# A change to a kernel

A Trainium2 kernel in raw Bass. Each change is traced through the code before it is run; then its result is given, and at the end why.

## The inputs

From the reference program:

~~~python
kernel_name = 'mk_decoder_postln_d1_seqx_r8_a6f1b9'
~~~

The reference program's inputs, by name, type and shape:

~~~text
x: float32 [4, 256, 512]
ctx_4096: float32 [4, 64, 512]
mask_1x1xSxS2_ff0: float32 [1, 1, 256, 64]
L0_attn_qkv_w: float32 [512, 1536]
L0_attn_qkv_b: float32 [1536]
L0_attn_out_w: float32 [512, 512]
L0_attn_out_b: float32 [512]
L0_xattn_q_proj_w: float32 [4096, 512]
L0_xattn_k_proj_w: float32 [1024, 512]
L0_xattn_v_proj_w: float32 [1024, 512]
L0_xattn_o_proj_w: float32 [512, 4096]
L0_xattn_q_norm_w: float32 [128]
L0_xattn_k_norm_w: float32 [128]
L0_ffn_gate_w: float32 [8, 512]
L0_ffn_base_w: float32 [512, 512]
L0_ffn_base_b: float32 [512]
L0_ffn_lora_A: float32 [8, 16, 512]
L0_ffn_lora_B: float32 [8, 512, 16]
~~~

## The kernel

This version passes the check below. Parts that the changes do not touch are left out, as marked.

~~~python
from contextlib import ExitStack
import concourse.bass as bass
from concourse import mybir
ALU = mybir.AluOpType
ACT = mybir.ActivationFunctionType
AX = mybir.AxisListType
F32 = mybir.dt.float32
F32R = mybir.dt.float32r
BF16 = mybir.dt.bfloat16
P = 128
B, SEQ, E = 4, 256, 512
NT = B * SEQ // P
KC = E // P
H, D = 32, 16
HQ = H // 4
NI = B * HQ
XH, XG, XD, XS = 32, 8, 128, 64
XR = XH // XG
NE, R = 8, 16
EPS = 1e-5
MASK_VAL = -66504.0
MASK_A, MASK_B = -1632.0, 163.0
KB = 1024
PASSES = ((0, 0), (0, 1), (1, 0))
assert MASK_A * MASK_B == 4 * MASK_VAL
def decoder_layer(nc, xT, x, ctxT, mask, wqkv, qkvb, wout, outb, wqT, wkT, wvT, woT, qn, kn,
                  gateT, baseT, baseb, loraAT, loraB, rope, ident, causal, order, out):
    with ExitStack() as ctx:
        base_at = 16512
        def at(name, kb, shape, dt):
            return nc.alloc_sbuf_tensor_at(name, shape, dt, offset=base_at + int(kb * KB))
        def sem(name):
            return ctx.enter_context(nc.semaphore(name))
        ps = ctx.enter_context(nc.psum_tensor("ps", [P, 8, 512], F32))
# ... lines 35 to 60 left out
        xs = at("xs", 132, [P, 2, 2, KC, P], F32R)
        qraw = at("qraw", 96, [P, 2, 512], F32)
        qrot = at("qrot", 100, [P, 2, 512], F32)
        qkvbs = at("qkvbs", 104, [P, 3, 512], F32)
        causf = at("causf", 118, [P, P], F32)
        qk = at("qk", 142, [P, NI, 2, 2, 64], F32)
        vx = at("vx", 174, [P, NI, 2, 4, D], F32)
        att = at("att", 191, [P, NI, 2, 64], F32)
        sb = at("sb", 104, [P, 2, 2, 4, SEQ], F32)
        pts = at("pts", 120, [P, 2, 512], F32)
        pack = at("pack", 84, [P, 2, 2, 4, 64], F32)
        qkt = at("qkt", 128, [P, 2, 2, SEQ], F32R)
        vst = at("vst", 140, [P, 2, 2, 4, 2 * D], F32)
        ot = at("ot", 138, [P, SEQ], F32)
        woraw = at("woraw", 72, [P, KC, 512], F32)
        wos = at("wos", 88, [P, 2, KC, 512], F32R)
        aT = at("aT", 80, [P, 2, 2, KC, P], F32R)
        attc = at("attc", 124, [P, 2, E], F32)
        x1c = at("x1c", 108, [P, 2, E], F32)
        ro = at("ro", 112, [P, 2, E], F32)
        xres = at("xres", 132, [P, 2, E], F32)
        yacc = at("yacc", 24, [P, NT, E], F32)
        x1T = at("x1T", 40, [P, 2, KC, B * SEQ], F32R)
        wqs = at("wqs", 72, [P, XR, 2, KC, P], F32R)
        wxs = at("wxs", 88, [P, XR, 2, E], F32R)
        vwa = at("vwa", 104, [P, 2, 2, 2, E], F32R)
        vwb = at("vwb", 191, [P, 2, 2, 2, E], F32R)
        pT = at("pT", 120, [P, 2, 2, 8, P], F32R)
        vsp = at("vsp", 136, [P, 2, B * XS], F32R)
        nrow = at("nrow", 138, [P, SEQ], F32)
        qT = at("qT", 142, [P, 2, B * SEQ], F32)
        sq = at("sq", 150, [P, 2, B * SEQ], F32)
        wqraw = at("wqraw", 158, [P, XR, KC, P], F32)
        wxraw = at("wxraw", 166, [P, XR, E], F32)
# ... lines 95 to 100 left out
        x2c = at("x2c", 142, [P, 2, E], F32)
        x2T = at("x2T", 40, [P, 2, KC, B * SEQ], F32R)
        lowm = at("lowm", 191, [P, NT, P], F32)
        lowT = at("lowT", 195, [P, NT, P], F32)
# ... lines 105 to 123 left out
        qkv_mm, qkv_free, rope_step, rope_done = map(sem, ("qkv_mm", "qkv_free", "rope_step", "rope_done"))
        pack_hi, packed, tr_q, tr_k, qt_ready, kt_ready = map(
            sem, ("pack_hi", "packed", "tr_q", "tr_k", "qt_ready", "kt_ready"))
        s_mm, s_max, s_free, s_exp = map(sem, ("s_mm", "s_max", "s_free", "s_exp"))
        v_ready, pt_mm, pt_sb, pts_free, ot_sb, ob_mm, o_rec, o_norm = map(
            sem, ("v_ready", "pt_mm", "pt_sb", "pts_free", "ot_sb", "ob_mm", "o_rec", "o_norm"))
# ... lines 130 to 145 left out
        NCONST = 10
        def over(ap, n):
            return ap.unsqueeze(len(ap.shape)).broadcast_to([*ap.shape, n])
        def heads(ap, n):
            return ap.rearrange("p (a b) -> p a b", a=n)
        def pt_bank(j):
            return (6, 0)[j % 2]
        def vws(b):
            return (vwa, vwb)[b // 2][:, b % 2]
        def f_bank(t):
            return (t + NT // 2) % NT if isinstance(t, int) else t - NT // 2
        def y_bank(c):
            return (7, 4)[c]
        block = ctx.enter_context(nc.Block())
        @block.sync
        def _(sp):
# ... lines 162 to 177 left out
                        sp.dma_start(xraw[:, s], xT[s]).then_inc(d_x[s], 16)
            with sp.Fori(1, NT // 2) as u:
                for s in range(2):
                    sp.wait_ge(x_lo, 2 * u + s - 1)
                    sp.wait_ge(x_hi, 2 * u + s - 1)
                    sp.dma_start(xraw[:, s], xT[2 * u + s]).then_inc(d_x[s], 16)
            sp.wait_ge(w_lo, 3)
            sp.wait_ge(w_hi, 3)
            sp.dma_start(woraw[:], wout.rearrange("(k p) n -> p k n", p=P)).then_inc(d_wo, 16)
            sp.wait_ge(qkv_mm, 3 * NT)
            for s in range(2):
                sp.dma_start(xres[:, s], x[s]).then_inc(d_xres[s], 16)
            sp.wait_ge(packed, 2 * NI)
            for j in range(XR):
                sp.dma_start(wqraw[:, j], wqT[j]).then_inc(d_wq[j], 16)
            for j in range(XR):
                sp.dma_start(wxraw[:, j], woT[j]).then_inc(d_wx[j], 16)
            with sp.Fori(1, NT // 2) as u:
                for s in range(2):
                    sp.wait_ge(o_sum, 2 * u + s - 1)
                    sp.dma_start(xres[:, s], x[2 * u + s]).then_inc(d_xres[s], 16)
            sp.wait_ge(a_copy, NT)
            sp.dma_start(garaw[:, :, 0:NE], gateT).then_inc(d_f, 16)
            sp.dma_start(garaw[:, :, NE:], loraAT).then_inc(d_f, 16)
            sp.dma_start(lbs[:], loraB).then_inc(d_f, 16)
            def wq_load(g, j):
                sp.wait_ge(wq_lo, XR * g + j - (XR - 1))
                sp.wait_ge(wq_hi, XR * g + j - (XR - 1))
                sp.dma_start(wqraw[:, j], wqT[XR * g + j]).then_inc(d_wq[j], 16)
            def wx_load(g, j):
                sp.wait_ge(wx_lo, XR * g + j - (XR - 1))
                sp.wait_ge(wx_hi, XR * g + j - (XR - 1))
                sp.dma_start(wxraw[:, j], woT[XR * g + j]).then_inc(d_wx[j], 16)
# ... lines 211 to 230 left out
        def _(pool):
            def minus(hi, lo, raw):
                return nc.gpsimd.tensor_tensor(lo, raw, hi.bitcast(F32), ALU.subtract)
# ... lines 234 to 247 left out
            def w_low(n):
                pool.wait_ge(d_w[n], 16)
                pool.wait_ge(w_hi, n + 1)
                minus(ws[:, 0, n], ws[:, 1, n], wraw[:, n]).then_inc(w_lo, 1)
# ... lines 252 to 266 left out
            nc.gpsimd.memset(pack[:, 1, 1, :, 3 * D], MASK_B).then_inc(pack_hi, 1)
            nc.gpsimd.memset(vst[:], 1.0).then_inc(v_ready, 1)
            pool.wait_ge(consts_ready, 4)
            pool.wait_ge(pack_hi, 1)
            pool.wait_ge(v_ready, 1)
            def pack_qk(i):
                pool.wait_ge(tr_k, i + 1)
                for a in range(2):
                    nat = qk[:, i, :, a, :].rearrange("p c (j d) -> p c j d", j=4)
                    hi = pack[:, a, :, :, 0:D]
                    hi2 = pack[:, a, :, :, (1 + a) * D:(2 + a) * D]
                    lo = pack[:, a, :, :, (2 - a) * D:(3 - a) * D]
                    nc.gpsimd.tensor_copy(hi.bitcast(F32R), nat).then_inc(pack_hi, 1)
                    nc.gpsimd.tensor_copy(hi2.bitcast(F32R), nat).then_inc(pack_hi, 1)
                    pool.wait_ge(pack_hi, 4 * i + 2 * a + 3)
                    pool.sem_inc(pool_passed, 1)
                    nc.gpsimd.tensor_tensor(lo, nat, hi, ALU.subtract).then_inc(packed, 1)
            def v_copy(i, par):
                nc.gpsimd.tensor_copy(vst[:, par, :, :, 0:D], vx[:, i]).then_inc(v_ready, 1)
            pool.wait_ge(rope_done, 2 * 2 + 1)
            pack_qk(0)
            v_copy(0, 0)
            pack_qk(1)
            pool.wait_ge(rope_done, 2 * NT + 1)
            with pool.Fori(1, NI // 2) as u:
                for par in range(2):
                    i = 2 * u + par
                    pack_qk(i)
                    pool.wait_ge(pts_free, 4 * i - 6)
                    v_copy(i - 1, 1 - par)
            pool.wait_ge(pts_free, 4 * NI - 6)
            v_copy(NI - 1, 1)
            def wq_low(h, j):
                pool.wait_ge(wq_hi, h + 1)
                minus(wqs[:, j, 0], wqs[:, j, 1], wqraw[:, j]).then_inc(wq_lo, 1)
            pool.wait_ge(wo_hi, 1)
            minus(wos[:, 0], wos[:, 1], woraw[:]).then_inc(wo_lo, 1)
            wq_low(0, 0)
            wq_low(1, 1)
            with pool.Fori(0, NT // 2) as u:
                for s in range(2):
                    pool.wait_ge(d_xres[s], 16 * u + 16)
                    nc.gpsimd.tensor_tensor(xres[:, s], xres[:, s], outbs[:], ALU.add).then_inc(o_res, 1)
                    pool.wait_ge(o_ve, 2 * u + s + 1)
                    nc.gpsimd.tensor_tensor(small[:, 64 + s:65 + s], small[:, 62 + s:63 + s], mhalf[:, 0:1],
                                            ALU.pow).then_inc(o_rstd, 1)
            def prob_of(j):
                return prob[:, j // 2, :, j % 2, :]
            def query_rms(h):
                pool.wait_ge(n_sb, h + 1)
                nc.gpsimd.tensor_tensor(small[:, 80:88], small[:, 72:80], mhalf[:], ALU.pow).then_inc(n_r, 1)
            def add_mask(h, j):
                p = prob_of(j)
                m = maskx[:].unsqueeze(1).broadcast_to([P, B, 2, XS])
                pool.wait_ge(p_scaled, h + 1)
                nc.gpsimd.tensor_tensor(p.rearrange("p (b c) k -> p b c k", b=B),
                                        p.rearrange("p (b c) k -> p b c k", b=B), m, ALU.add).then_inc(p_masked, 1)
            def less_max(h, j):
                pool.wait_ge(p_max, h + 1)
                nc.gpsimd.tensor_tensor(prob_of(j), prob_of(j), over(small[:, 88:96], XS),
                                        ALU.subtract).then_inc(p_sub, 1)
            def over_sum(h, j):
                pool.wait_ge(p_rec, h + 1)
                nc.gpsimd.tensor_tensor(prob_of(j), prob_of(j), over(small[:, 104:112], XS),
                                        ALU.mult).then_inc(p_norm, 1)
            def wx_low(h, j):
                pool.wait_ge(wx_hi, h + 1)
                minus(wxs[:, j, 0], wxs[:, j, 1], wxraw[:, j]).then_inc(wx_lo, 1)
            def finish(g, more):
                h = XR * g + 3
                less_max(h, 3)
                wx_low(h, 3)
                over_sum(h, 3)
                if more:
                    wq_low(h + 4, 3)
            def attend(g, more):
                h = XR * g
                if more:
# ... lines 345 to 379 left out
            def layer2(t, s):
                pool.wait_ge(f_ve, t + 1)
                nc.gpsimd.tensor_tensor(small[:, 162 + s:163 + s], small[:, 160 + s:161 + s], mhalf[:, 0:1],
                                        ALU.pow).then_inc(f_rstd, 1)
                pool.wait_ge(f_x2, t + 1)
                nc.gpsimd.tensor_tensor(yacc[:, t], x2c[:, s], basebs[:], ALU.add).then_inc(f_bias, 1)
# ... lines 386 to 398 left out
        def _(act):
            def copy(dst, src):
                return nc.scalar.activation(dst, src, ACT.Copy)
            act.sem_inc(q_free, 2)
            act.sem_inc(g_sb, 2)
            for u in range(4):
                act.wait_ge(k_mm, u + 1)
                for g in range(4):
                    act.wait_ge(k_sq, 4 * u + g)
                    nc.scalar.activation(junk[:], ps[:, u, g * XD:(g + 1) * XD], ACT.Square,
                                         accum_out=small[:, 4 * u + g:4 * u + g + 1]).then_inc(k_sq, 1)
            act.wait_ge(dve_consts, 1)
            for u in range(4):
                act.wait_ge(k_tr, u + 1)
                n, t = u // 2, u % 2
                nc.scalar.activation(KTx[:, 4 * n:4 * n + 4, t * P:(t + 1) * P], heads(ps[:, 4 + u % 2, :], 4),
                                     ACT.Copy, scale=wqk[:, 0:1]).then_inc(k_done, 1)
            def q_out(i):
                act.wait_ge(tr_q, i + 1)
                copy(qkt[:, 0].rearrange("p a b -> p (a b)"), ps[:, 0, :]).then_inc(qt_ready, 1)
            def k_out(i):
                act.wait_ge(tr_k, i + 2)
                copy(qkt[:, 1].rearrange("p a b -> p (a b)"), ps[:, 1, :]).then_inc(kt_ready, 1)
            def exps(i, par, c):
                act.wait_ge(s_free, 2 * i + c + 3)
                nc.scalar.activation(sb[:, par, c], sb[:, par, c], ACT.Exp, scale=0.25).then_inc(s_exp, 1)
            def pt_out(i, exp_next, k_next):
                for f in range(4):
                    act.wait_ge(pt_mm, 4 * i + f + 1)
                    act.wait_ge(pts_free, 4 * i + f + 1)
                    copy(pts[:, f % 2], ps[:, pt_bank(f), :]).then_inc(pt_sb, 1)
                    if f == 1 and k_next:
                        k_out(i + 2)
                    if f == 1 and exp_next is not None:
                        exps(i + 1, exp_next, 0)
            def ot_out(i, first=False):
                act.wait_ge(pts_free, 4 * i + 6)
                if not first:
                    act.wait_ge(ob_mm, i)
                copy(ot[:], ps[:, 7, 0:SEQ]).then_inc(ot_sb, 1)
            def a_copies(u, s):
                act.wait_ge(o_norm, HQ * (u + 1))
                copy(heads(attc[:, s], HQ), att[:, bass.ds(u * HQ, HQ), s, :]).then_inc(a_copy, 1)
            def a_parts(u, s):
                t = 2 * u + s
                act.wait_ge(a_tr, t + 1)
                copy(aT[:, s, 0], heads(ps[:, 2 + s, :], 4)).then_inc(a_hi, 1)
            def x1_parts(u, s):
                t = 2 * u + s
                act.wait_ge(x1_tr, t + 1)
                copy(x1T[:, 0, :, bass.ds(t * P, P)], heads(ps[:, 6 + s, :], 4)).then_inc(x1_hi, 1)
                copy(yacc[:, t], x1c[:, s]).then_inc(y_init, 1)
            act.sem_inc(y_init, 2)
            q_out(0)
            k_out(0)
            q_out(1)
            k_out(1)
            exps(0, 0, 0)
            exps(0, 0, 1)
            q_out(2)
            pt_out(0, 1, True)
            exps(1, 1, 1)
            ot_out(0, True)
            with act.Fori(1, NI // 2 - 1) as u:
                for par in range(2):
                    i = 2 * u + par
                    q_out(i + 1)
                    pt_out(i - 1, par, True)
                    exps(i, par, 1)
                    ot_out(i - 1)
            for i in (NI - 2, NI - 1):
                if i < NI - 1:
                    q_out(i + 1)
                pt_out(i - 1, i % 2, i < NI - 1)
                exps(i, i % 2, 1)
                ot_out(i - 1)
                a_copies(0, i % 2)
            pt_out(NI - 1, None, False)
            a_parts(0, 0)
            ot_out(NI - 1)
            act.wait_ge(a_tr, 1)
            a_copies(1, 0)
# ... lines 481 to 497 left out
            def q_parts(g, j, nh):
                act.wait_ge(q_mm, 8 * g + 2 * j + nh + 1)
                sl = slice(nh * 512, nh * 512 + 512)
                nc.scalar.activation(sq[:, j % 2, sl], ps[:, nh, :], ACT.Square)
                copy(qT[:, j % 2, sl], ps[:, nh, :]).then_inc(q_free, 1)
            def xt_high(g, k):
                act.wait_ge(xt_mm, 4 * g + k + 1)
                copy(pT[:, 0, k // 2, 4 * (k % 2):4 * (k % 2) + 4, :], heads(ps[:, 4, :], 4)).then_inc(xt_hi, 1)
            def norm_row(g, j):
                act.wait_ge(n_mm, XR * g + j + 1)
                copy(nrow[:], ps[:, 3, 0:SEQ]).then_inc(n_row, 1)
            def vw_high(g, n):
                act.wait_ge(vw_mm, 8 * g + n + 2)
                pair, head = n // 4, n % 4
                for d in range(2):
                    last = copy(vws(2 * pair + d)[XS * (head % 2):XS * (head % 2 + 1), 0, head // 2, :],
                                ps[XS * d:XS * (d + 1), 5 + n % 2, :])
                last.then_inc(vw_hi, 1)
            def exp_of(g, j):
                act.wait_ge(p_sub, XR * g + j + 1)
                p = prob[:, j // 2, :, j % 2, :]
                nc.scalar.activation(p, p, ACT.Exp).then_inc(p_exp, 1)
            def z_high(g):
                act.wait_ge(vw_mm, 8 * g + 1)
                copy(vsp[:, 0], VTx[:, g, :]).then_inc(z_hi, 1)
            def group(g, one, two):
                for n in range(2):
# ... lines 525 to 565 left out
            def last_projection(g):
# ... lines 567 to 575 left out
                act.wait_ge(d_f, 64)
                copy(gas[:, 0], garaw[:]).then_inc(b_hi, 1)
                for n in range(4, 8):
                    vw_high(g, n)
                act.wait_ge(q_mm, 8 * XG)
                copy(bases[:, 0], baseraw[:]).then_inc(b_hi, 1)
            group(0, True, False)
            with act.Fori(1, XG) as g:
                group(g, True, True)
            last_projection(XG - 1)
            def x2_parts(t, s):
                act.wait_ge(f_tr, t + 1)
                copy(x2T[:, 0, :, bass.ds(t * P, P)], heads(ps[:, s, :], 4)).then_inc(f_hi, 1)
            def gates_out(t, s):
                act.wait_ge(g_mm, t + 1)
                copy(gl[:, t], ps[:, 2 + s, 0:NE + P]).then_inc(g_sb, 1)
            x2_parts(0, 0)
            x2_parts(1, 1)
# ... lines 594 to 601 left out
            for n in range(2):
                act.wait_ge(l_tr, n + 1)
                copy(lowT[:, 4 * n:4 * n + 4], heads(ps[:, 2 + n, :], 4)).then_inc(l_sb, 1)
            def sum_out(t, s):
                act.wait_ge(l_mm, t + 1)
                act.wait_ge(h_out, t + 1)
                copy(fo[:, s], ps[:, f_bank(t), :]).then_inc(h_sum, 1)
            for t in range(NT // 2):
                sum_out(t, t % 2)
# ... lines 611 to 614 left out
        def _(dve):
            tt = nc.vector.tensor_tensor
            def high(hi, raw):
                return nc.vector.tensor_copy(hi, raw)
            def stats(src, at6, at2, step, n):
                nc.vector.bn_stats(small[:, at6:at6 + 6], src).then_inc(step, 1)
                dve.wait_ge(step, n + 1)
                dve.sem_inc(dve_passed, 1)
                nc.vector.bn_aggr(small[:, at2:at2 + 2], small[:, at6:at6 + 6]).then_inc(step, 1)
                dve.wait_ge(step, n + 2)
# ... lines 625 to 633 left out
            def kv_high(n):
                dve.wait_ge(d_kv[n], 16)
                high(kvs[:, n % 2, 0], kvraw[:, n]).then_inc(kv_hi, 1)
            def key_ms(u):
                dve.wait_ge(k_sq, 4 * u + 4)
                nc.vector.tensor_scalar(small[:, 16 + 4 * u:20 + 4 * u], small[:, 4 * u:4 * u + 4], 1.0 / XD, EPS,
                                        ALU.mult, ALU.add).then_inc(k_ms, 1)
            def key_scale(u):
                dve.wait_ge(k_r, u + 1)
                tt(heads(knat[:, u], 4), heads(ps[:, u, :], 4), over(small[:, 32 + 4 * u:36 + 4 * u], XD),
                   ALU.mult).then_inc(k_nat, 1)
            def kv_low(n):
                dve.wait_ge(kv_hi, n + 1)
                dve.wait_ge(kv_lo, n)
                tt(kvs[:, n % 2, 1], kvraw[:, n], kvs[:, n % 2, 0].bitcast(F32), ALU.subtract).then_inc(kv_lo, 1)
            def value_out(v):
                dve.wait_ge(v_mm, v + 1)
                nc.vector.tensor_copy(VTx[:, 2 * v:2 * v + 2], heads(ps[:, 6 + v % 2, :], 2)).then_inc(v_done, 1)
            def w_high(n):
                dve.wait_ge(d_w[n], 16)
                high(ws[:, 0, n], wraw[:, n]).then_inc(w_hi, 1)
            def x_high(u, s):
                dve.wait_ge(d_x[s], 16 * u + 16)
                high(xs[:, s, 0], xraw[:, s]).then_inc(x_hi, 1)
# ... lines 658 to 688 left out
            dve.wait_ge(kv_lo, 4)
            def project(u, s, more):
                t = 2 * u + s
                dve.wait_ge(rope_done, 2 * t + 1)
                for n in range(2):
                    dve.wait_ge(qkv_mm, 3 * t + n + 1)
                    tt(qraw[:, n], ps[:, 3 * s + n, :], qkvbs[:, n], ALU.add).then_inc(qkv_free, 1)
                dve.wait_ge(qkv_mm, 3 * t + 3)
                tt(vx[:, bass.ds(u * HQ, HQ), s, :, 0:D],
                   ps[:, 3 * s + 2, :].rearrange("p (a j d) -> p a j d", a=HQ, j=4),
# ... lines 699 to 702 left out
                for a in range(2):
                    half = slice((1 - a) * D // 2, (2 - a) * D // 2)
                    own = slice(a * D // 2, (a + 1) * D // 2)
                    sin = ropes[:, s, 1, own].unsqueeze(1).broadcast_to([P, 2 * H, D // 2])
                    tt(rot[:, :, own], raw[:, :, half], sin, ALU.mult).then_inc(rope_step, 1)
                dve.wait_ge(rope_step, 4 * t + 2)
                for n in range(2):
# ... lines 710 to 724 left out
            def top_of(c):
                return heads(small[:, 112 + 4 * c:116 + 4 * c], 2)
            def scores_of(c):
                return ps[:, 2 + 2 * c:4 + 2 * c, :].rearrange("p r (j k) -> p r j k", j=2)
            def score_max(i, c):
                dve.wait_ge(s_mm, 2 * i + c + 1)
                nc.vector.tensor_reduce(top_of(c), scores_of(c), AX.X, ALU.max).then_inc(s_max, 1)
            def less_max(i, par, c):
                dve.wait_ge(s_max, 2 * i + c + 1)
                tt(sb[:, par, c].rearrange("p (j r) k -> p r j k", r=2), scores_of(c), over(top_of(c), SEQ),
                   ALU.subtract).then_inc(s_free, 1)
            out_of = ps[:, 7, SEQ:].rearrange("p (h d) -> p h d", d=2 * D)
            def sum_over(i):
                dve.wait_ge(ob_mm, i + 1)
                nc.vector.reciprocal(small[:, 120:128], out_of[:, :, D]).then_inc(o_rec, 1)
            def norm_out(i):
                dve.wait_ge(o_rec, i + 1)
                tt(att[:, i].rearrange("p c (j d) -> p (c j) d", d=D), out_of[:, :, 0:D], over(small[:, 120:128], D),
                   ALU.mult).then_inc(o_norm, 1)
            def quad(i, par, norm=True):
                score_max(i, 0)
                less_max(i, par, 0)
                if norm:
                    sum_over(i - 2)
                    norm_out(i - 2)
                score_max(i, 1)
                less_max(i, par, 1)
# ... lines 752 to 762 left out
            def wq_high(g, j):
                dve.wait_ge(d_wq[j], 16 * g + 16)
                high(wqs[:, j, 0], wqraw[:, j]).then_inc(wq_hi, 1)
# ... lines 766 to 769 left out
            def a_low(t, s):
                dve.wait_ge(a_hi, t + 1)
                tt(aT[:, s, 1], heads(ps[:, 2 + s, :], 4), aT[:, s, 0].bitcast(F32), ALU.subtract).then_inc(a_lo, 1)
            def x1_low(t, s):
                dve.wait_ge(x1_hi, t + 1)
                own = bass.ds(t * P, P)
                tt(x1T[:, 1, :, own], heads(ps[:, 6 + s, :], 4), x1T[:, 0, :, own].bitcast(F32),
                   ALU.subtract).then_inc(x1_free, 1)
            def layer1(t, s):
                dve.wait_ge(o_mm, t + 1)
                dve.wait_ge(o_res, t + 1)
                tt(ro[:, s], ps[:, 4 + s, :], xres[:, s], ALU.add).then_inc(o_sum, 1)
                dve.wait_ge(o_sum, t + 1)
                stats(ro[:, s], 128 + 6 * s, 140 + 2 * s, o_stat, 2 * t)
                nc.vector.tensor_scalar(small[:, 62 + s:63 + s], small[:, 141 + 2 * s:142 + 2 * s], EPS, None,
                                        ALU.add).then_inc(o_ve, 1)
                dve.wait_ge(o_rstd, t + 1)
                dve.wait_ge(y_init, t + 1)
                nc.vector.tensor_scalar(x1c[:, s], ro[:, s], small[:, 140 + 2 * s:141 + 2 * s],
                                        small[:, 64 + s:65 + s], ALU.subtract, ALU.mult).then_inc(x1_done, 1)
# ... lines 790 to 804 left out
            def wx_high(g, j):
                dve.wait_ge(d_wx[j], 16 * g + 16)
                high(wxs[:, j, 0], wxraw[:, j]).then_inc(wx_hi, 1)
            def mean_square(g, j):
                dve.wait_ge(n_tr, XR * g + j + 1)
                sums = ps[:, 3, SEQ:].rearrange("p (c b e) -> p b c e", c=2, b=B)[:, :, :, 0]
                nc.vector.tensor_scalar(small[:, 72:80].rearrange("p (b c) -> p b c", b=B), sums, 1.0 / XD, EPS,
                                        ALU.mult, ALU.add).then_inc(n_sb, 1)
            def scores_out(g, j):
                dve.wait_ge(sx_mm, XR * g + j + 1)
                dve.wait_ge(n_r, XR * g + j + 1)
                tt(prob[:, j // 2, :, j % 2, :], heads(ps[:, 2, :], 8), over(small[:, 80:88], XS), ALU.mult
                   ).then_inc(p_scaled, 1)
            def row_max(g, j):
                dve.wait_ge(p_masked, XR * g + j + 1)
                nc.vector.tensor_reduce(small[:, 88:96], prob[:, j // 2, :, j % 2, :], AX.X, ALU.max
                                        ).then_inc(p_max, 1)
            def row_sum(g, j):
                dve.wait_ge(p_exp, XR * g + j + 1)
                nc.vector.tensor_reduce(small[:, 96:104], prob[:, j // 2, :, j % 2, :], AX.X, ALU.add
                                        ).then_inc(p_sum, 1)
                dve.wait_ge(p_sum, XR * g + j + 1)
                nc.vector.reciprocal(small[:, 104:112], small[:, 96:104]).then_inc(p_rec, 1)
            def xt_low(g, k):
                dve.wait_ge(xt_hi, 4 * g + k + 1)
                own = slice(4 * (k % 2), 4 * (k % 2) + 4)
                tt(pT[:, 1, k // 2, own, :], heads(ps[:, 4, :], 4), pT[:, 0, k // 2, own, :].bitcast(F32),
                   ALU.subtract).then_inc(xt_lo, 1)
            def vw_low(g, n):
                dve.wait_ge(vw_hi, 8 * g + n + 1)
                pair, head = n // 4, n % 4
                for d in range(2):
                    own = slice(XS * (head % 2), XS * (head % 2 + 1))
                    last = tt(vws(2 * pair + d)[own, 1, head // 2, :], ps[XS * d:XS * (d + 1), 5 + n % 2, :],
                              vws(2 * pair + d)[own, 0, head // 2, :].bitcast(F32), ALU.subtract)
                last.then_inc(vw_free, 1)
            def y_sum(g, b, c):
                dve.wait_ge(y_mm, 8 * g + 2 * b + c + 1)
                tt(yacc[:, 2 * b + c], ps[:, y_bank(c), :], yacc[:, 2 * b + c], ALU.add).then_inc(y_add, 1)
            def next_wq(g, j):
                dve.wait_ge(q_mm, 8 * g + 2 * j + 2)
                wq_high(g + 1, j)
            def group(g, one, two, more):
                if two:
                    xt_low(g - 1, 0)
# ... lines 850 to 931 left out
            def layer2a(t, s):
                dve.wait_ge(y_add, 8 * (XG - 1) + t + 3)
                stats(yacc[:, t], 144 + 6 * s, 156 + 2 * s, f_stat, 2 * t)
                nc.vector.tensor_scalar(small[:, 160 + s:161 + s], small[:, 157 + 2 * s:158 + 2 * s], EPS, None,
                                        ALU.add).then_inc(f_ve, 1)
            def layer2b(t, s, first=False):
                dve.wait_ge(f_rstd, t + 1)
                if not first:
                    dve.wait_ge(f_bias, t - 1)
                nc.vector.tensor_scalar(x2c[:, s], yacc[:, t], small[:, 156 + 2 * s:157 + 2 * s],
                                        small[:, 162 + s:163 + s], ALU.subtract, ALU.mult).then_inc(f_x2, 1)
            def x2_low(t, s):
                dve.wait_ge(f_hi, t + 1)
                own = bass.ds(t * P, P)
                tt(x2T[:, 1, :, own], heads(ps[:, s, :], 4), x2T[:, 0, :, own].bitcast(F32), ALU.subtract
                   ).then_inc(f_lo, 1)
# ... lines 948 to 984 left out
            def then(ins):
                ins.then_inc(r_step, 1)
                steps[0] += 1
                dve.wait_ge(r_step, steps[0])
# ... lines 989 to 1013 left out
            def layer3a(t, s):
                dve.wait_ge(h_sum, t + 1)
                stats(fo[:, s], 168 + 6 * s, 184 + 2 * s, h_stat, 2 * t)
                nc.vector.tensor_scalar(small[:, 180 + s:181 + s], small[:, 185 + 2 * s:186 + 2 * s], EPS, None,
                                        ALU.add).then_inc(h_ve, 1)
            def layer3b(u, s, first=False):
                dve.wait_ge(h_rstd, 2 * u + s + 1)
                if not first:
                    dve.wait_ge(d_out[s], 16 * u)
                nc.vector.tensor_scalar(fout[:, s], fo[:, s], small[:, 184 + 2 * s:185 + 2 * s],
                                        small[:, 182 + s:183 + s], ALU.subtract, ALU.mult).then_inc(h_out, 1)
            layer3a(0, 0)
            layer3a(1, 1)
            layer3b(0, 0, True)
            layer3a(2, 0)
            layer3b(0, 1, True)
            layer3a(3, 1)
            layer3b(1, 0)
# ... lines 1032 to 1038 left out
        def _(pe):
            mm = nc.tensor.matmul
            def product(dst, left, right):
                n = [(k, a, b) for k in range(KC) for a, b in PASSES]
                for at_, (k, a, b) in enumerate(n):
                    last = mm(dst, left(a, k), right(b, k), start=at_ == 0, stop=at_ == len(n) - 1)
                return last
            def turn(dst, src):
                return nc.tensor.transpose(dst, src, identf[:])
            pe.sem_inc(pts_free, 2)
            pe.sem_inc(tr_k, 1)
            pe.sem_inc(vw_mm, 1)
            pe.wait_ge(ctx_lo, 1)
            for n in range(2):
                pe.wait_ge(kv_lo, n + 1)
                for t in range(2):
                    product(ps[:, 2 * n + t, :], lambda a, k: ctxs[:, a, k, t * P:(t + 1) * P],
                            lambda b, k: kvs[:, n, b, k, :]).then_inc(k_mm, 1)
            for v in range(4):
# ... lines 1058 to 1060 left out
                for g in range(2):
                    own = slice((2 * (v % 2) + g) * XD, (2 * (v % 2) + g + 1) * XD)
                    last = product(ps[:, 6 + v % 2, g * B * XS:(g + 1) * B * XS],
                                   lambda a, k: kvs[:, v // 2, a, k, own], lambda b, k: ctxs[:, b, k, :])
                last.then_inc(v_mm, 1)
            pe.wait_ge(d_const, 16 * NCONST)
# ... lines 1067 to 1074 left out
            with pe.Fori(0, NT // 2) as u:
                for s in range(2):
                    t = 2 * u + s
                    pe.wait_ge(x_lo, t + 1)
                    for n in range(3):
                        pe.wait_ge(w_lo, n + 1)
                        pe.wait_ge(qkv_free, 3 * t + n + 1)
                        product(ps[:, 3 * s + n, :], lambda a, k: xs[:, s, a, k, :],
                                lambda b, k: ws[:, b, n, k, :]).then_inc(qkv_mm, 1)
            def turn_att(t, s):
                pe.wait_ge(a_copy, t + 1)
                for k in range(KC):
                    last = turn(ps[:, 2 + s, k * P:(k + 1) * P], attc[:, s, k * P:(k + 1) * P])
                last.then_inc(a_tr, 1)
            def out_product(t, s):
                pe.wait_ge(a_lo, t + 1)
                product(ps[:, 4 + s, :], lambda a, k: aT[:, s, a, k, :], lambda b, k: wos[:, b, k, :]
                        ).then_inc(o_mm, 1)
            def turn_x1(t, s):
                pe.wait_ge(x1_done, t + 1)
                pe.wait_ge(x1_free, t + 1)
                for k in range(KC):
                    last = turn(ps[:, 6 + s, k * P:(k + 1) * P], x1c[:, s, k * P:(k + 1) * P])
                last.then_inc(x1_tr, 1)
            def turn_qk(i):
                pe.wait_ge(packed, 2 * i + 2)
                for a, done in ((0, tr_q), (1, tr_k)):
                    for p in range(2):
                        for c in range(2):
                            last = turn(ps[:, a, (2 * p + c) * P:(2 * p + c + 1) * P],
                                        pack[:, a, c, 2 * p:2 * p + 2, :].rearrange("p j d -> p (j d)"))
                    last.then_inc(done, 1)
            def scores(i, c):
                pe.wait_ge(qt_ready, i + 1)
                pe.wait_ge(kt_ready, i + 1)
                pe.wait_ge(s_free, 2 * i + c + 1)
                for j in range(4):
                    own = slice(64 * (j % 2), 64 * (j % 2) + 3 * D + 1)
                    mm(ps[:, 2 + 2 * c + j % 2, (j // 2) * SEQ:(j // 2 + 1) * SEQ],
                       qkt[own, 0, j // 2, c * P:(c + 1) * P], qkt[own, 1, j // 2, :], start=j < 2, stop=False)
                for r in range(2):
                    last = mm(heads(ps[:, 2 + 2 * c + r, :], 2)[:, :, c * P:(c + 1) * P], diagb[:],
                              causb[:].unsqueeze(1).broadcast_to([P, 2, P]), start=False, stop=True)
                last.then_inc(s_mm, 1)
            def values(i, par, first=False, last_two=False):
                def pv(j):
                    pe.wait_ge(pt_sb, 4 * i + j + 1)
                    for kc in range(2):
                        last = mm(ps[32 * j:32 * j + 2 * D, 7, 0:SEQ], vst[:, par, kc, j, :],
                                  pts[:, j % 2, kc * SEQ:(kc + 1) * SEQ], start=kc == 0, stop=kc == 1)
                    last.then_inc(pts_free, 1)
                pe.wait_ge(s_exp, 2 * i + 2)
                for j in range(4):
                    if j == 1:
                        pe.wait_ge(qt_ready, NI if last_two else i + 3)
                    elif j:
                        pe.wait_ge(pt_sb, 4 * i + j - 1)
                    for kc in range(2):
                        for c in range(2):
                            last = turn(ps[:, pt_bank(j), (2 * kc + c) * P:(2 * kc + c + 1) * P],
                                        sb[:, par, c, j, kc * P:(kc + 1) * P])
                    last.then_inc(pt_mm, 1)
                    if j == 1:
                        pe.wait_ge(v_ready, i + 2)
                        if not first:
                            pe.wait_ge(o_norm, i)
                    if j == 3 and not last_two:
                        scores(i + 2, 0)
                    if j:
                        pv(j - 1)
                pv(3)
            def turn_out(i):
                pe.wait_ge(ot_sb, i + 1)
                for c in range(2):
                    last = turn(ps[:, 7, SEQ + c * P:SEQ + (c + 1) * P], ot[:, c * P:(c + 1) * P])
                last.then_inc(ob_mm, 1)
            pe.wait_ge(qkv_free, 3 * NT + 3)
            turn_qk(0)
            pe.wait_ge(qkv_free, 3 * NT + 6)
            scores(0, 0)
            scores(0, 1)
            turn_qk(1)
            scores(1, 0)
            scores(1, 1)
            turn_qk(2)
            values(0, 0, True)
            with pe.Fori(1, NI // 2 - 1) as u:
                for par in range(2):
                    i = 2 * u + par
                    scores(i, 1)
                    turn_qk(i + 1)
                    turn_out(i - 2)
                    values(i - 1, 1 - par)
            scores(NI - 2, 1)
            turn_qk(NI - 1)
            turn_out(NI - 4)
            values(NI - 3, 1)
            scores(NI - 1, 1)
            turn_out(NI - 3)
            values(NI - 2, 0, last_two=True)
            turn_out(NI - 2)
            turn_att(0, 0)
            turn_att(1, 1)
            values(NI - 1, 1, last_two=True)
            def queries(g, j, nh):
                pe.wait_ge(wq_lo, XR * g + j + 1)
                pe.wait_ge(q_free, 8 * g + 2 * j + nh + 1)
                product(ps[:, nh, :], lambda a, k: wqs[:, j, a, k, :],
                        lambda b, k: x1T[:, b, k, nh * 512:(nh + 1) * 512]).then_inc(q_mm, 1)
            pe.wait_ge(wo_lo, 1)
            out_product(0, 0)
            turn_out(NI - 1)
            with pe.Fori(1, NT // 2) as u:
                turn_att(2 * u, 0)
# ... lines 1189 to 1198 left out
            def norms_scores(g, j):
# ... lines 1200 to 1202 left out
                for b in range(B):
                    last = mm(ps[32 * b:32 * (b + 1), 3, 0:SEQ], ones[:], sq[:, j % 2, b * SEQ:(b + 1) * SEQ],
                              start=True, stop=True)
                last.then_inc(n_mm, 1)
                for t in range(NT):
                    last = mm(ps[:, 2, t * XS:(t + 1) * XS], qT[:, j % 2, t * P:(t + 1) * P],
                              KTx[:, g, t // 2 * XS:(t // 2 + 1) * XS], start=True, stop=True)
                last.then_inc(sx_mm, 1)
                pe.wait_ge(n_row, h + 1)
                for c in range(2):
                    last = turn(ps[:, 3, SEQ + c * P:SEQ + (c + 1) * P], nrow[:, c * P:(c + 1) * P])
                last.then_inc(n_tr, 1)
            def turn_probs(g, k):
                pe.wait_ge(p_norm, XR * g + 2 * (k // 2) + 2)
                pe.wait_ge(xt_lo, 4 * g + k + 1)
                if k == 0:
                    pe.wait_ge(y_add, 8 * g + 2)
                for q in range(4):
                    t = 4 * (k % 2) + q
                    last = turn(ps[:, 4, q * P:(q + 1) * P],
                                prob[:, k // 2, t].rearrange("p h k -> p (h k)"))
                last.then_inc(xt_mm, 1)
            def values_out(g, n):
                pe.wait_ge(z_lo, g + 1)
                pe.wait_ge(wx_lo, XR * g + n % 4 + 1)
                pe.wait_ge(vw_free, 8 * g + n + 1)
                for i, (a, w) in enumerate(PASSES):
                    last = mm(ps[:, 5 + n % 2, :], vsp[:, a, n // 4 * P:(n // 4 + 1) * P], wxs[:, n % 4, w, :],
                              start=i == 0, stop=i == 2)
                last.then_inc(vw_mm, 1)
            def outputs(g, b, c):
                pe.wait_ge(xt_lo, 4 * g + 5)
                pe.wait_ge(vw_free, 8 * g + 4 * (b // 2) + 6)
                pe.wait_ge(y_add, 8 * g + 2 * b + c + 1)
                n = [(p, a, w) for p in range(2) for a, w in PASSES]
                for i, (p, a, w) in enumerate(n):
                    last = mm(ps[:, y_bank(c), :], pT[:, a, p, 2 * b + c, :], vws(b)[:, w, p, :],
                              start=i == 0, stop=i == 5)
                last.then_inc(y_mm, 1)
# ... lines 1242 to 1312 left out
            def turn_x2(t, s):
                pe.wait_ge(f_x2, t + 1)
                for k in range(KC):
                    last = turn(ps[:, s, k * P:(k + 1) * P], x2c[:, s, k * P:(k + 1) * P])
                last.then_inc(f_tr, 1)
            def x2_of(t):
                return lambda a, k: x2T[:, a, k, t * P:(t + 1) * P]
            def gates(t):
                pe.wait_ge(f_lo, t + 1)
                pe.wait_ge(g_sb, t + 1)
                product(ps[:, 2 + t % 2, 0:NE + P], x2_of(t), lambda b, k: gas[:, b, k, :]).then_inc(g_mm, 1)
            def base(t):
                n = [(k, a, b) for k in range(KC) for a, b in PASSES]
                for i, (k, a, b) in enumerate(n):
                    mm(ps[:, f_bank(t), :], x2_of(t)(a, k), bases[:, b, k, :], start=i == 0, stop=False)
            def residual(t):
                pe.wait_ge(f_bias, t + 1)
                mm(ps[:, f_bank(t), :], identf[:], yacc[:, t], start=False, stop=False)
            def lora(t):
                pe.wait_ge(l_sb, t // 4 + 1)
                mm(ps[:, f_bank(t), :], lowT[:, t], lbs[:], start=False, stop=True).then_inc(l_mm, 1)
            turn_x2(0, 0)
            turn_x2(1, 1)
# ... lines 1336 to 1362 left out
def tables(np):
    half = D // 2
    freq = (1.0 / np.float32(10000.0) ** (np.arange(half, dtype=np.float32) / np.float32(half))).astype(np.float32)
    ang = np.arange(SEQ, dtype=np.float32)[:, None] * freq[None, :]
    cos, sin = np.cos(ang), np.sin(ang)
    rope = np.stack([np.concatenate([cos, cos], -1), np.concatenate([-sin, sin], -1)], 1)
    rope = rope.reshape(2, P, 2, D).transpose(1, 0, 2, 3)
    causal = MASK_B * (np.arange(P)[None, :] > np.arange(P)[:, None])
    return {"rope": rope, "ident": np.eye(P), "causal": causal, "order": np.arange(NE, 0, -1)}
def kernel(x, ctx_4096, mask_1x1xSxS2_ff0, L0_attn_qkv_w, L0_attn_qkv_b, L0_attn_out_w, L0_attn_out_b,
# ... lines 1373 to 1377 left out
    def chunks(w):
        return np.asarray(w).reshape(w.shape[0], -1, P).transpose(2, 1, 0)
# ... lines 1380 to 1399 left out
    for name, v in a.items():
        v = np.ascontiguousarray(v)
        arrays[f"in_{name}"] = v
        aps[name] = nc.dram_tensor(f"in_{name}", v.shape, mybir.dt.from_np(v.dtype), kind="ExternalInput").ap()
    aps["out"] = nc.dram_tensor("out_y", (NT, P, E), F32, kind="ExternalOutput").ap()
# ... lines 1405 to 1408 left out
~~~

## The check

Each version is built for the chip and then run in the instruction-level simulator with its race detector on. The run must end, and the outputs must be finite and agree with the reference within bounds. A version can fail by a data race, a semaphore race, a deadlock, NaN or inf, wrong values, a read of memory that it has not written, or a refusal by the build. The simulator fills memory that was never written with NaN and refuses most reads of bytes that still belong to an earlier tile.

## Change 1, to the kernel above

~~~diff
--- before.py
+++ after.py
@@ -67,7 +67,7 @@
         vx = at("vx", 174, [P, NI, 2, 4, D], F32)
         att = at("att", 191, [P, NI, 2, 64], F32)
         sb = at("sb", 104, [P, 2, 2, 4, SEQ], F32)
-        pts = at("pts", 120, [P, 2, 512], F32)
+        pts = at("pts", 120, [P, 4, 512], F32)
         pack = at("pack", 84, [P, 2, 2, 4, 64], F32)
         qkt = at("qkt", 128, [P, 2, 2, SEQ], F32R)
         vst = at("vst", 140, [P, 2, 2, 4, 2 * D], F32)
@@ -75,7 +75,7 @@
         woraw = at("woraw", 72, [P, KC, 512], F32)
         wos = at("wos", 88, [P, 2, KC, 512], F32R)
         aT = at("aT", 80, [P, 2, 2, KC, P], F32R)
-        attc = at("attc", 124, [P, 2, E], F32)
+        attc = at("attc", 36, [P, 2, E], F32)
         x1c = at("x1c", 108, [P, 2, E], F32)
         ro = at("ro", 112, [P, 2, E], F32)
         xres = at("xres", 132, [P, 2, E], F32)
@@ -292,9 +292,9 @@
                 for par in range(2):
                     i = 2 * u + par
                     pack_qk(i)
-                    pool.wait_ge(pts_free, 4 * i - 6)
+                    pool.wait_ge(pts_free, 4 * i - 4)
                     v_copy(i - 1, 1 - par)
-            pool.wait_ge(pts_free, 4 * NI - 6)
+            pool.wait_ge(pts_free, 4 * NI - 4)
             v_copy(NI - 1, 1)
             def wq_low(h, j):
                 pool.wait_ge(wq_hi, h + 1)
@@ -426,13 +426,13 @@
                 for f in range(4):
                     act.wait_ge(pt_mm, 4 * i + f + 1)
                     act.wait_ge(pts_free, 4 * i + f + 1)
-                    copy(pts[:, f % 2], ps[:, pt_bank(f), :]).then_inc(pt_sb, 1)
+                    copy(pts[:, f], ps[:, pt_bank(f), :]).then_inc(pt_sb, 1)
                     if f == 1 and k_next:
                         k_out(i + 2)
                     if f == 1 and exp_next is not None:
                         exps(i + 1, exp_next, 0)
             def ot_out(i, first=False):
-                act.wait_ge(pts_free, 4 * i + 6)
+                act.wait_ge(pts_free, 4 * i + 8)
                 if not first:
                     act.wait_ge(ob_mm, i)
                 copy(ot[:], ps[:, 7, 0:SEQ]).then_inc(ot_sb, 1)
@@ -1045,7 +1045,7 @@
                 return last
             def turn(dst, src):
                 return nc.tensor.transpose(dst, src, identf[:])
-            pe.sem_inc(pts_free, 2)
+            pe.sem_inc(pts_free, 4)
             pe.sem_inc(tr_k, 1)
             pe.sem_inc(vw_mm, 1)
             pe.wait_ge(ctx_lo, 1)
@@ -1116,33 +1116,29 @@
                     last = mm(heads(ps[:, 2 + 2 * c + r, :], 2)[:, :, c * P:(c + 1) * P], diagb[:],
                               causb[:].unsqueeze(1).broadcast_to([P, 2, P]), start=False, stop=True)
                 last.then_inc(s_mm, 1)
-            def values(i, par, first=False, last_two=False):
-                def pv(j):
-                    pe.wait_ge(pt_sb, 4 * i + j + 1)
-                    for kc in range(2):
-                        last = mm(ps[32 * j:32 * j + 2 * D, 7, 0:SEQ], vst[:, par, kc, j, :],
-                                  pts[:, j % 2, kc * SEQ:(kc + 1) * SEQ], start=kc == 0, stop=kc == 1)
-                    last.then_inc(pts_free, 1)
-                pe.wait_ge(s_exp, 2 * i + 2)
-                for j in range(4):
-                    if j == 1:
+            def turn_probs_pair(i, par, half, last_two=False):
+                for j in (2 * half, 2 * half + 1):
+                    if j == 0:
+                        pe.wait_ge(s_exp, 2 * i + 2)
+                    elif j == 1:
                         pe.wait_ge(qt_ready, NI if last_two else i + 3)
-                    elif j:
+                    else:
                         pe.wait_ge(pt_sb, 4 * i + j - 1)
                     for kc in range(2):
                         for c in range(2):
                             last = turn(ps[:, pt_bank(j), (2 * kc + c) * P:(2 * kc + c + 1) * P],
                                         sb[:, par, c, j, kc * P:(kc + 1) * P])
                     last.then_inc(pt_mm, 1)
-                    if j == 1:
-                        pe.wait_ge(v_ready, i + 2)
-                        if not first:
-                            pe.wait_ge(o_norm, i)
-                    if j == 3 and not last_two:
-                        scores(i + 2, 0)
-                    if j:
-                        pv(j - 1)
-                pv(3)
+            def values(i, par, first=False):
+                pe.wait_ge(v_ready, i + 2)
+                if not first:
+                    pe.wait_ge(o_norm, i)
+                for j in range(4):
+                    pe.wait_ge(pt_sb, 4 * i + j + 1)
+                    for kc in range(2):
+                        last = mm(ps[32 * j:32 * j + 2 * D, 7, 0:SEQ], vst[:, par, kc, j, :],
+                                  pts[:, j, kc * SEQ:(kc + 1) * SEQ], start=kc == 0, stop=kc == 1)
+                    last.then_inc(pts_free, 1)
             def turn_out(i):
                 pe.wait_ge(ot_sb, i + 1)
                 for c in range(2):
@@ -1155,27 +1151,29 @@
             scores(0, 1)
             turn_qk(1)
             scores(1, 0)
-            scores(1, 1)
-            turn_qk(2)
-            values(0, 0, True)
+            def quad(i, par, out=True, more=True):
+                if more:
+                    turn_qk(i + 1)
+                turn_probs_pair(i - 1, 1 - par, 0, not more)
+                if out:
+                    turn_out(i - 2)
+                scores(i, 1)
+                turn_probs_pair(i - 1, 1 - par, 1)
+                if more:
+                    scores(i + 1, 0)
+                values(i - 1, 1 - par, not out)
+            quad(1, 1, out=False)
             with pe.Fori(1, NI // 2 - 1) as u:
                 for par in range(2):
-                    i = 2 * u + par
-                    scores(i, 1)
-                    turn_qk(i + 1)
-                    turn_out(i - 2)
-                    values(i - 1, 1 - par)
-            scores(NI - 2, 1)
-            turn_qk(NI - 1)
-            turn_out(NI - 4)
-            values(NI - 3, 1)
-            scores(NI - 1, 1)
-            turn_out(NI - 3)
-            values(NI - 2, 0, last_two=True)
+                    quad(2 * u + par, par)
+            quad(NI - 2, 0)
+            quad(NI - 1, 1, more=False)
             turn_out(NI - 2)
             turn_att(0, 0)
             turn_att(1, 1)
-            values(NI - 1, 1, last_two=True)
+            for half in range(2):
+                turn_probs_pair(NI - 1, 1, half, True)
+            values(NI - 1, 1)
             def queries(g, j, nh):
                 pe.wait_ge(wq_lo, XR * g + j + 1)
                 pe.wait_ge(q_free, 8 * g + 2 * j + nh + 1)
~~~

### Trace

1. The diff, hunk by hunk.
- `pts` grows from [P,2,512] to [P,4,512] F32 at KB 120.
- `attc` moves from KB 124 to KB 36.
- Pool: the waits on `pts_free` before `v_copy` become 4i-4 and 4*NI-4.
- ACT: `pt_out` writes `pts[:, f]`, and `ot_out` waits `pts_free` 4i+8.
- PE: the starting `sem_inc(pts_free, ...)` becomes 4.
- PE: `values` splits into `turn_probs_pair` (banks 6 and 0, `pt_mm`) and a plain `values` (bank 7, `pts_free`). The call of `scores(i + 2, 0)` inside it is gone.
- PE: a new `quad(i)` issues `turn_qk(i+1)`, half 0 of the turns of i-1, `turn_out(i-2)`, `scores(i,1)`, half 1, `scores(i+1,0)`, `values(i-1)`. The prologue and tail are rewritten with it.

2. Does the larger `pts` fit? 4*512*4 = 8 KiB, so it covers KB 120 to 128. `sb` is 2*2*4*256*4 = 16 KiB, KB 104 to 120, and `qkt` starts at 128. The neighbours touch without overlap. `pT` at 120 belongs to the later cross phase and already overlapped `pts`.

3. Does `attc` at KB 36 to 40 meet `yacc`? `yacc` covers 24 to 40, two KiB per t, so `attc[:,0]` is `yacc[:,6]` and `attc[:,1]` is `yacc[:,7]`. `x1_parts` writes `yacc[:,6]` after `a_tr`-dependent work: `act.wait_ge(x1_tr, t + 1)` with t=6 needs `x1_done` 7, which needs `o_mm` 7, which needs `a_lo` 7, which needs the turn of `attc` for t=6. The same chain holds for t=7. No printed access conflicts. Buffers in the omitted allocation lines could also lie there; those lines are left out.

4. Are the `pts_free` counts right? After `values(k)` the count is 4+4(k+1) = 4k+8. ACT slot f of i waits 4i+f+1, which is the end of use f in `values(i-1)`: 4+4(i-1)+f+1 = 4i+f+1. For i=0 the waits are 1 to 4, met by the initial 4. `v_copy(i-1)` reuses the `vst` half of `values(i-3)`: 4(i-3)+8 = 4i-4, as written. The last, `v_copy(NI-1)`, needs 4*NI-4, as written. `ot_out(i)` needs 4i+8, as written. All agree.

5. Are banks 6 and 0 free for the turns? j=2 waits `pt_sb` 4i+1 (bank 6 copied) and j=3 waits 4i+2 (bank 0 copied). j=0 of the next i follows `values(i-1)` on PE, whose last wait is `pt_sb` 4(i-1)+4. j=1 writes bank 0, where `turn_qk` put q; its wait `qt_ready` i+3 covers `q_out(i+2)`. For `turn_qk(i+1)` itself, bank 0 was last filled by turn j=3 of i-2, copied before `values(i-2)` finished its waits. Bank 1 needs `k_out(i)`: `scores(i,0)` at the end of `quad(i-1)` waited `kt_ready` i+1. The banks close.

6. Who protects `qkt`, which has one copy of q and one of k? `q_out(i)` is `act.wait_ge(tr_q, i + 1)` followed by a write of `qkt[:, 0]`. `k_out(i)` is `act.wait_ge(tr_k, i + 2)` followed by a write of `qkt[:, 1]`. Neither waits on `s_mm` or on any signal from `scores`. The only protection is PE order: if all scores of i come before `turn_qk(i+1)`, then `tr_q` and `tr_k` imply that those reads are over, since the Trainium skill's TensorE page says matmuls start and complete in program order. Before the change, `scores(i, 1)` stood before `turn_qk(i + 1)`. In the new `quad`, `turn_qk(i + 1)` stands before `scores(i, 1)`.

7. First trip, `quad(1, 1, out=False)`. PE has issued `turn_qk(0)`, `scores(0,0)`, `scores(0,1)`, `turn_qk(1)`, `scores(1,0)`. It now issues `turn_qk(2)`: `tr_q` becomes 3 and `tr_k` becomes 4 (1 initial plus 3). ACT, after `exps(0,0,1)`, reaches `q_out(2)`, whose wait is `tr_q` 3, and overwrites `qkt[:,0]` with q of quad 2. PE half 0, j=1, waits `qt_ready` 0+3 = 3, which is exactly that `q_out(2)`. Then `scores(1,1)` reads `qkt[own, 0, j // 2, 128:256]`. It therefore always reads q of 2 in place of q of 1. This access is ordered, yet the value is wrong on every schedule.

8. The k half in the same trip. ACT `pt_out(0, 1, True)` waits `pt_mm` 1 and 2, both from half 0. After the f=1 copy it calls `k_out(2)`, whose wait is `tr_k` 4, already met, and writes `qkt[:,1]` over 256 columns and both pairs. PE has issued `scores(1,1)` straight after half 0; its waits are `qt_ready` 2, `kt_ready` 2 and `s_free` 4. None of these covers `k_out(2)`, which makes `kt_ready` 3. Nothing that ACT waited for comes after `scores(1,1)` on PE. So the PE read and the ACT write of the same SBUF bytes have no order in either direction. Could `s_free` order it indirectly? `s_free` 4 comes from DVE's `less_max(0,·,1)` on scores of 0, long before `k_out(2)`. `exps(1,1,0)` comes after `k_out(2)` on ACT and depends only on `scores(1,0)`. Nothing closes the suspicion.

9. A middle trip, i=10, repeats it: `turn_qk(11)` gives `tr_k` 13, `k_out(11)` runs after f=1 of `pt_out(9)` with wait 13, and `scores(10,1)` needs only `kt_ready` 11. `turn_out(8)` between them waits `ot_sb` 9, from the preceding ACT trip, so it adds no order. In the last trip, `quad(31, more=False)`, there is no `turn_qk` and no overwrite, so that one is sound.

10. Could the run stop before the conflict? `turn_qk(2)` needs `packed` 6, and Pool's `pack_qk(2)` waits `tr_k` 3, met by `turn_qk(1)`. `v_copy(1)` waits `pts_free` 4, met at the start. Half 0 needs `s_exp` 2 and `qt_ready` 3, both supplied. In steady state DVE's `sum_over(i-2)` needs `turn_out(i-2)`, issued before `scores(i,1)`. `scores(i+1,0)` needs `kt_ready` i+2 from `k_out(i+1)`, which ACT reaches after half 0. `values(i-1)` needs `o_norm` i-1, from `norm_out(i-2)`. No cycle appears.

11. Forecast. The pool, `pts` and bank counts hold. The reordered `turn_qk(i+1)` and half 0, both now ahead of `scores(i,1)`, remove the only guard on single-buffered `qkt`. The result is a certain wrong q in `scores(1,1)` and an unordered write of k by `k_out(2)` against the same matmuls. The race detector meets the unordered pair during the run, before outputs are compared, so a data race ranks first and wrong values second.

Verdict before the run: it fails with a data race (chance of passing: 2 in 100).

### Result

The version failed with a data race.

~~~text
RaceCondition: Single-core race (core 0)
WRITE(qkt_85) without proper synchronization with prior op READ(qkt_85) which is PE instruction #499, but this WRITE is only synchronized with PE instructions through #498.
Prior Instruction I-3013 :  PE Matmult wait:S[s_free]>=4 out=[dt.float32@ps_set+2048:[[4096, 128], [1, 256]]] in=[dt.float32r@qkt_85_set+512:[[1024, 49], [1, 256]], dt.float32r@qkt_85_set+128:[[1024, 49], [1, 128]]] start_tensor_calc=True stop_tensor_calc=False tile_size=(64, 128) tile_position=(0, 0) 
Current Instruction I-899 : ACT Activation wait:S[tr_k]>=4 out=[dt.float32r@qkt_85_set+512:[[1024, 128], [1, 512]]] in=[dt.float32@ps_set+512:[[4096, 128], [1, 512]], 0, 1, 0] func=ActivationFunctionType.Copy  update:S[kt_ready]++1
~~~

## Trying a fix

Step 8 found this fault: the message's write at `tr_k` 4 is `k_out(2)` into `qkt[:, 1]`, and PE #499, waiting `s_free` 4, is `scores(1, 1)`. The repair must issue `scores(i, 1)` before `turn_qk(i + 1)`, which also cures step 7's wrong q.

~~~diff
--- before.py
+++ after.py
@@ -1153,4 +1153,5 @@
             scores(1, 0)
             def quad(i, par, out=True, more=True):
+                scores(i, 1)
                 if more:
                     turn_qk(i + 1)
@@ -1158,5 +1159,4 @@
                 if out:
                     turn_out(i - 2)
-                scores(i, 1)
                 turn_probs_pair(i - 1, 1 - par, 1)
                 if more:
~~~

Both halves of the scores now precede the `turn_qk` whose counts release `q_out` and `k_out`, so `qkt` is guarded again. Half 0 still follows `turn_qk(i + 1)`, so its `qt_ready` wait is met. `scores(i, 1)` needs only the previous trip's `less_max`, so no cycle appears. The split turns, four `pts` slots and counts stay. The remaining risk is a left-out buffer under the enlarged `pts` or the moved `attc`. Chance of passing: 85 in 100.

The patched version passed the check.

The pass confirms that `scores(i, 1)` ahead of `turn_qk(i + 1)` cures the fault (the patched version was not run on a chip). "needs only the previous trip's `less_max`" is false: `scores` also waits for `qt_ready` and `kt_ready` i+1, already met by `scores(i, 0)`. The "must" in the try is too strong: the order is needed only while `qkt` holds one copy of q and one of k and no other wait orders their writers after `scores(i, 1)`. Given up is `scores(i, 1)` between the turn halves; the split stays. The larger `pts` and the moved `attc` were not tested alone. No second place needs mending.

## Why change 1 failed

The deciding rule is that `tr_q` and `tr_k` cover only the PE work issued before the transposes that raise them. It comes from the code and from the Trainium skill's TensorE page on program-order completion. Before the change, both scores of a quad stood ahead of the next `turn_qk`, and that order protected the single `qkt`. A chip would be harmed (not run): through the wait on `qt_ready`, the wrong q is read whatever the timing.

The trace in hindsight. The forecast was right: step 8 decided it and named the exact pair, and its order question is settled by the result. The certain wrong q of step 7 was never reached by a comparison, but follows from the printed waits; in the patched version `scores(i, 1)` reads q before `turn_qk(i + 1)` can release the next `q_out`. The patched version keeps the same `attc`, `pts` and count changes, which supports steps 2 to 4 in the simulator. Step 3 left buffers in omitted lines open; the pass met no conflict there. The start of `s_free`, implied in step 8, also rests on left-out lines.

To carry over. When matmuls or transposes are reordered on PE, list each buffer whose writer waits only on a semaphore raised by a PE instruction, and check that every older PE read of that buffer still comes before the increment in PE order, or is ordered before the write by another wait.
